# A change to a kernel

A Trainium2 kernel in raw Bass. Each change is traced through the code before it is run; then its result is given, and at the end why.

## The inputs

From the reference program:

~~~python
kernel_name = 'mk_vit_tower_d2_tok_img1024_r4_329e6b'
~~~

The reference program's inputs, by name, type and shape:

~~~text
x: float32 [32, 3, 96, 96]
L0_tok_ln1_g: float32 [768]
L0_tok_ln1_b: float32 [768]
L0_tok_W_proj: float32 [768, 256]
L0_tok_b_proj: float32 [256]
L0_tok_ln2_g: float32 [256]
L0_tok_ln2_b: float32 [256]
L0_tok_cls_token: float32 [1, 1, 256]
L0_tok_pos_emb: float32 [1, 37, 256]
L0_attn_W_Q: float32 [256, 256]
L0_attn_W_K: float32 [256, 256]
L0_attn_W_V: float32 [256, 256]
L0_attn_W_O: float32 [256, 256]
L0_attn_q_ln_w: float32 [16]
L0_attn_q_ln_b: float32 [16]
L0_attn_k_ln_w: float32 [16]
L0_attn_k_ln_b: float32 [16]
L0_attn_sparse_W_V: float32 [16, 16, 128]
L0_attn_sparse_W_O: float32 [16, 128, 16]
L0_ffn_gate_w: float32 [256, 8]
L0_ffn_w1: float32 [8, 256, 1024]
L0_ffn_b1: float32 [8, 1024]
L0_ffn_w2: float32 [8, 1024, 256]
L0_ffn_b2: float32 [8, 256]
L1_attn_W_DQ: float32 [256, 32]
L1_attn_b_DQ: float32 [32]
L1_attn_W_UQ: float32 [32, 1024]
L1_attn_b_UQ: float32 [1024]
L1_attn_W_DKV: float32 [256, 32]
L1_attn_b_DKV: float32 [32]
L1_attn_W_UK: float32 [32, 1024]
L1_attn_b_UK: float32 [1024]
L1_attn_W_UV: float32 [32, 1024]
L1_attn_b_UV: float32 [1024]
L1_attn_W_QR: float32 [32, 256]
L1_attn_b_QR: float32 [256]
L1_attn_W_KR: float32 [256, 32]
L1_attn_b_KR: float32 [32]
L1_attn_W_O: float32 [1024, 256]
L1_attn_b_O: float32 [256]
L1_ffn_router_w: float32 [16, 256]
L1_ffn_gate_up_proj: float32 [16, 256, 512]
L1_ffn_down_proj: float32 [16, 256, 256]
L1_ffn_shared_gate_w: float32 [1024, 256]
L1_ffn_shared_up_w: float32 [1024, 256]
L1_ffn_shared_down_w: float32 [256, 1024]
~~~

## The kernel

This version passes the check below. Parts that the changes do not touch are left out, as marked.

~~~python
import concourse.bass as bass
from concourse import mybir
from contextlib import ExitStack
F32 = mybir.dt.float32
BF16 = mybir.dt.bfloat16
I32 = mybir.dt.int32
U32 = mybir.dt.uint32
ALU = mybir.AluOpType
ACT = mybir.ActivationFunctionType
AX = mybir.AxisListType
P = 128
B, C, HW, PS = 32, 3, 96, 16
G = HW // PS
ED = 256
KC = ED // P
PD = C * PS * PS
PC = PD // P
NP = G * G
S = NP + 1
TOK = B * S
NT = 10
QP = 64
# ... lines 23 to 29 stand in the diff
E1, FF1, NT1, SF = 16, 256, 25, 1024
assert NT0 == (TOK + E0 * (P - 1)) // P and NT1 == (TOK + E1 * (P - 1)) // P
BLOCKS = [(0, 512), (512, 512), (1024, TOK - 1024)]
class Chain:
    def __init__(self, engine, sem, per=None):
        self.engine, self.sem, self.per, self.base, self.n = engine, sem, per, 0, 0
    def at(self, i):
        assert self.n in (0, self.per), (self.n, self.per)
        self.base, self.n = i * self.per, 0
    def did(self, ins):
        ins.then_inc(self.sem, 1)
        self.n += 1
    def wait(self):
        self.engine.wait_ge(self.sem, self.base + self.n)
def pipelined(engine, n, *stages):
    longest = max(delay for _, delay in stages)
    def step(at, r=None):
        for f, delay in stages:
            i = at - delay
            if r is not None:
                f(r * 2 + i, i % 2, r + i // 2)
            elif 0 <= i < n:
                f(i, i % 2, i // 2)
    first = (longest + 3) // 2
    for at in range(2 * first):
        step(at)
    with engine.Fori(first, n // 2) as r:
        step(0, r)
        step(1, r)
    for at in range(2 * (n // 2), n + longest):
        step(at)
def vit_tower(nc, a, out):
    ctx = ExitStack()
    with ctx:
        def sb(name, shape, dt=F32):
            return ctx.enter_context(nc.sbuf_tensor(name, shape, dt))[:]
        def sem(name):
            return ctx.enter_context(nc.semaphore(name))
        sorted_x = [nc.dram_tensor("sorted_x0", (NT0 * P, ED), F32, kind="Internal").ap(),
                    nc.dram_tensor("sorted_x1", (NT1 * P, ED), F32, kind="Internal").ap()]
        sorted_y = [nc.dram_tensor("sorted_y0", (NT0 * P, ED), F32, kind="Internal").ap(),
                    nc.dram_tensor("sorted_y1", (NT1 * P, ED), F32, kind="Internal").ap()]
        shuffled = nc.dram_tensor("shuffled", (HD0, S * H0, B), F32, kind="Internal").ap()
        h = sb("h", [P, NT, ED])
        xn = sb("xn", [P, NT, ED])
        xT = sb("xT", [P, KC, NT * P])
# ... lines 76 to 78 left out
        average = sb("average", [P, P])
        ones_row = sb("ones_row", [1, P])
        before = sb("before", [P, P], BF16)
# ... lines 82 to 85 left out
        eps_col = sb("eps_col", [P, 1])
# ... lines 87 to 158 left out
        raw = rawsq.take(QKR, 512)
        sq = rawsq.take(QKR, 512)
# ... lines 161 to 221 left out
        psum = ctx.enter_context(nc.psum_tensor("psum", [P, 8 * 512], F32))
        def bank(b, n=1):
            return psum[:, 512 * b:512 * (b + n)]
# ... lines 225 to 247 left out
        cls_pos = xn[0:32, NT - 1, :]
        loads["cls"] = [(h[0:32, NT - 1, :], pos[0, 0:1, :].broadcast_to((32, ED))),
                        (cls_pos, a["L0_tok_cls_token"][0, 0:1, :].broadcast_to((32, ED)))]
        def rows(name):
            return a[name].rearrange("(k p) e -> p k e", p=P)
        loads["attn0"] = [(wq_raw, rows("L0_attn_W_Q")), (wk_raw, rows("L0_attn_W_K")),
                          (wv_raw, rows("L0_attn_W_V")), (wo_raw, rows("L0_attn_W_O")),
                          (sparse_v[0:H0], a["L0_attn_sparse_W_V"]), (sparse_o[0:H0], a["L0_attn_sparse_W_O"])]
        loads["small"] = [(d[:, :],
                           a[n].rearrange("(q d o) -> q d o", q=1, o=1).broadcast_to((P // HD0, HD0, 1)))
                          for d, n in ((q_w, "L0_attn_q_ln_w"), (q_b, "L0_attn_q_ln_b"),
                                       (k_w, "L0_attn_k_ln_w"), (k_b, "L0_attn_k_ln_b"))]
        loads["small"] += [(gate_w0, rows("L0_ffn_gate_w")), (router1, a["L1_ffn_router_w"]), (b2, a["L0_ffn_b2"])]
        loads["small"] += [(b1_rows[:], a["L0_ffn_b1"].rearrange("e (c p) -> (e c) p", p=P))]
        row = lambda name: a[name].rearrange("(o e) -> o e", o=1)
        col = lambda name: a[name].rearrange("(d o) -> d o", o=1)
        loads["attn1"] = [
            (down_u[:, :, 0:DC], rows("L1_attn_W_DQ")), (down_u[:, :, 64:64 + DC], rows("L1_attn_W_DQ")),
            (down_k[:, :, 0:DC], rows("L1_attn_W_DKV")), (down_k[:, :, DC:2 * DC], rows("L1_attn_W_KR")),
            (bias_u[0:DC, :], col("L1_attn_b_DQ")), (bias_u[64:64 + DC, :], col("L1_attn_b_DQ")),
            (bias_k[0:DC, :], col("L1_attn_b_DKV")), (bias_k[DC:2 * DC, :], col("L1_attn_b_KR")),
            (uk_raw[0:DC, :], a["L1_attn_W_UK"]), (uk_raw[64:65, :], row("L1_attn_b_UK")),
            (uq_raw[0:DC, :], a["L1_attn_W_UQ"]), (uq_raw[DC:DC + 1, :], row("L1_attn_b_UQ")),
            (uv_raw[0:DC, :], a["L1_attn_W_UV"]), (uv_raw[DC:DC + 1, :], row("L1_attn_b_UV")),
            (qr_raw[0:DC, :, DC:2 * DC], a["L1_attn_W_QR"].rearrange("c (h r) -> c h r", h=H1)),
            (qr_raw[DC:DC + 1, :, DC:2 * DC], row("L1_attn_b_QR").rearrange("o (h r) -> o h r", h=H1)),
            (wo1_raw, rows("L1_attn_W_O"))]
        w1v = w1.rearrange("p (e k f) -> p e k f", e=E0, k=KC)
        w2v = w2.rearrange("p (e c n) -> p e c n", e=E0, n=ED)
        W1 = a["L0_ffn_w1"].rearrange("e (k p) f -> p e k f", p=P)
        W2 = a["L0_ffn_w2"].rearrange("e (c p) n -> p e c n", p=P)
        loads["w1"] = [(w1v[:, e], W1[:, e]) for e in range(E0)]
        loads["w2"] = [(w2v[:, e], W2[:, e]) for e in range(E0)]
        guv = gate_up.rearrange("p (e k f) -> p e k f", e=E1, k=KC)
        dv = down.rearrange("p (e c n) -> p e c n", e=E1, n=ED)
        GU = a["L1_ffn_gate_up_proj"].rearrange("e (k p) f -> p e k f", p=P)
        DN = a["L1_ffn_down_proj"].rearrange("e (c p) n -> p e c n", p=P)
        loads["gate_up"] = [(guv[:, e], GU[:, e]) for e in range(E1)]
        loads["down"] = [(dv[:, 2 * e:2 * e + 2], DN[:, 2 * e:2 * e + 2]) for e in range(E1 // 2)]
        loads["shared"] = [(g_raw, rows("L1_ffn_shared_gate_w")), (up_raw, rows("L1_ffn_shared_up_w")),
                           (d_raw, rows("L1_ffn_shared_down_w"))]
        load_sem = {name: sem(f"ld_{name}") for name in loads}
        def arrived(engine, name, n=None):
            engine.wait_ge(load_sem[name], 16 * (len(loads[name]) if n is None else n))
# ... lines 292 to 298 stand in the diff
         bias2_mm,
         lat_mm, lat_ready, keys_mm, keys_ready, at1_zeroed, u_ready, lk_ready, lv_mm, lv_ready,
         s1_mm, s1_taken, p1_exp, p1_sum, p1_norm, t1_mm, pT1_ready, c1_mm, c1_taken, o1_mm, bias_added,
         w_mm, w_ready, shg_mm, shu_mm, silu_ready, sT_ready, sho_mm, sho_taken, stored, xscaled) = [sem(n) for n in """
# ... lines 303 to 309 stand in the diff
         bias2_mm
         lat_mm lat_ready keys_mm keys_ready at1_zeroed u_ready lk_ready lv_mm lv_ready
         s1_mm s1_taken p1_exp p1_sum p1_norm t1_mm pT1_ready c1_mm c1_taken o1_mm bias_added
         w_mm w_ready shg_mm shu_mm silu_ready sT_ready sho_mm sho_taken stored xscaled""".split()]
        rows_loaded = [[sem(f"rows_loaded{l}{s}") for s in range(2)] for l in range(2)]
        rows_mm = [sem(f"rows_mm{l}") for l in range(2)]
        rowsT_ready = [sem(f"rowsT_ready{l}") for l in range(2)]
        hid_mm = [sem(f"hid_mm{l}") for l in range(2)]
        hid_ready = [sem(f"hid_ready{l}") for l in range(2)]
        hidT_mm = [sem(f"hidT_mm{l}") for l in range(2)]
        hidT_ready = [sem(f"hidT_ready{l}") for l in range(2)]
        y_mm = [sem(f"y_mm{l}") for l in range(2)]
        y_ready = [sem(f"y_ready{l}") for l in range(2)]
        y_stored = [[sem(f"y_stored{l}{s}") for s in range(2)] for l in range(2)]
        experts_done = sem("experts_done")
        spread, reshuffled, tile_order = sem("spread"), sem("reshuffled"), sem("tile_order")
        def to_tiles(c):
            y = yT[:, c, :].rearrange("p (n b) -> p n b", b=B)
            o = ctxT[:, c, :].rearrange("p (n b) -> p n b", b=B)
            yield (o[:, 0:4 * G, :].rearrange("p (t j) b -> p t j b", j=4),
                   y[:, 1:1 + 4 * G, :].rearrange("p (j t) b -> p t j b", j=4))
            late_o = o[:, 4 * G:6 * G, :].rearrange("p (u w r) b -> p w u r b", w=2, r=2)
            late_y = y[:, 1 + 4 * G:1 + 6 * G, :].rearrange("p (r w u) b -> p w u r b", r=2, w=2)
            for w in range(2):
                yield late_o[:, w], late_y[:, w]
            yield o[:, S - 1, :], y[:, 0, :]
        gathered = [sem(f"gathered{t}") for t in range(NT)]
        silu1, mixed = sem("silu1"), sem("mixed")
        QK = [(which, c, n) for which in range(2) for c in range(KC) for n in range(len(BLOCKS))]
        SCALE0, SCALE1 = HD0 ** -0.5, (DK + DC) ** -0.5
        PREP = ["q", "k", "v", "woT", "uk0", "uk1", "uq", "uv", "keyT", "mix", "router", "woe", "b1", "valO",
                "bias_o"]
        PREP_AT = 5
        MIX = PREP.index("mix")
        def prep_done(n):
            return 1 + n + 1 - (n >= MIX)
        NCUT = 9
        def halves(n):
            return [(0, 5), (5, NT)] if n else [(0, G), (G, NT)]
        e_of = [E0, E1]
        nt_of = [NT0, NT1]
        block = ctx.enter_context(nc.Block())
        @block.sync
        def _(sp):
# ... lines 354 to 375 left out
            sp.wait_ge(q_norm, len(QK) // 2)
            sp.wait_ge(k_norm, len(QK) // 2)
# ... lines 378 to 419 left out
        def _(pool):
# ... lines 421 to 426 left out
            ch.wait()
            for v, at in ((bias_u, DC), (bias_u, 64 + DC), (bias_k, 2 * DC)):
                ch.did(pool.affine_select(out=v[:], in_=v[:], pattern=[[0, 1]], compare_op=ALU.not_equal,
                                          fill=1.0, base=-at, channel_multiplier=1))
                ch.wait()
            pool.memset(ones_row[:], 1.0).then_inc(prep_zeroed, 1)
            def select(v, pattern, op, fill, base, mult):
                ch.did(pool.affine_select(out=v, in_=v, pattern=pattern, compare_op=op, fill=fill, base=base,
                                          channel_multiplier=mult))
                ch.wait()
            ch.did(pool.memset(ident[:], 0.0))
            ch.did(pool.memset(block16[:], 1.0))
            ch.did(pool.memset(ones16[:], 1.0))
            ch.did(pool.memset(before[:], 1.0))
            ch.did(pool.memset(lower_e[:], 1.0))
            ch.did(pool.memset(eps_col[:], EPS))
            ch.wait()
            select(ident[:], [[-1, P]], ALU.not_equal, 1.0, 0, 1)
            select(block16[:], [[-16, 8], [0, 16]], ALU.is_ge, 0.0, 0, 1)
            select(block16[:], [[16, 8], [0, 16]], ALU.is_ge, 0.0, 15, -1)
            select(before[:], [[1, P]], ALU.is_gt, 0.0, 0, -1)
            select(lower_e[:], [[1, E1], [-1, E1]], ALU.is_gt, 0.0, 0, 0)
            ch.did(pool.iota(iota_e[:], pattern=[[1, 34]], base=0, channel_multiplier=0,
                             allow_small_or_imprecise_dtypes=True))
            ch.did(pool.iota(thresholds[:], pattern=[[P, NT]], base=0, channel_multiplier=0,
                             allow_small_or_imprecise_dtypes=True))
            ch.wait()
            pool.sem_inc(consts_ready, 1)
            arrived(pool, "pos")
            arrived(pool, "proj")
            hp = h[:, 0:NCUT, :]
            pool.tensor_tensor(out=hp, in0=hp, in1=ln2_b.rearrange("p (o e) -> p o e", o=1)
                               .broadcast_to((P, NCUT, ED)), op=ALU.add).then_inc(pos_ready, 1)
            arrived(pool, "cls")
            pool.tensor_tensor(out=h[0:32, NT - 1, :], in0=h[0:32, NT - 1, :], in1=cls_pos, op=ALU.add)\
                .then_inc(pos_ready, 1)
            pool.wait_ge(embedded, 1)
            pool.wait_ge(prep_out, prep_done(len(PREP) - 1))
            for v in (q_ring, xv, v_ring, p_ring):
                last = pool.memset(v, 0.0)
                ch.did(last)
            ch.wait()
            pool.sem_inc(at0_zeroed, 1)
            for v, (which, c, bl) in enumerate(QK):
# ... lines 471 to 476 stand in the diff
                                       op=ALU.mult).then_inc(k_norm, 1)
            pool.wait_ge(khead_ready, 1 + len(QK) // 2)
            ln_tok = xT.rearrange("p k (n b) -> p k b n", b=B)
            def front(i, s, k):
                pool.wait_ge(v_mm, i)
                for k in range(KC):
                    ins = pool.tensor_copy(xv[:, s, k, :].rearrange("p (j n) -> p j n", j=2)[:, :, 0:S],
                                           ln_tok[:, k, bass.ds(i * 2, 2), 0:S])
                    ins.then_inc(xv_ready, 1)
                pool.wait_ge(s_mm, i)
                for c in range(KC):
                    pool.tensor_tensor(
                        out=k_ring[s][:, c],
                        in0=kn[:, c, bass.ds(i * 2, 2), :].rearrange("p j (o n) -> p j o n", o=1)
                        .broadcast_to((P, 2, 4, S)),
                        in1=k_of[:].rearrange("p (o h q) -> p o h q", o=1, q=1).broadcast_to((P, 2, 4, S)),
                        op=ALU.mult).then_inc(k_ready, 1)
            def back(i, s, k):
                pool.wait_ge(p_sum, i + 1)
                pv = p_ring[:, s, :, 0:S]
                pool.tensor_tensor(out=pv, in0=pv, in1=sm[:, s, :].rearrange("p (g o) -> p g o", o=1)
                                   .broadcast_to((P, 16, S)), op=ALU.mult).then_inc(p_norm, 1)
            pipelined(pool, PAIRS, (front, 0), (back, 1))
            def scatter(l):
                pool.wait_ge(slots_ready, l + 1)
                pool.wait_ge(zero_stored, 16 * 7)
                for t in range(NT):
                    n = P if t < NT - 1 else B
                    pool.indirect_dma_start(
                        out=sorted_x[l], out_offset=bass.IndirectOffsetOnAxis(
                            ap=slot[0:n, l, t:t + 1].bitcast(U32), axis=0),
                        in_=xn[0:n, t, :], in_offset=None).then_inc(scattered, 16)
            def store_rows(l):
                ys = sorted_y[l].rearrange("(t p) e -> p t e", p=P)
                def store(i, s, k):
                    pool.wait_ge(y_ready[l], i + 1)
                    pool.dma_start(ys[:, bass.ds(i, 1), :], rows_out[l][:, s:s + 1, :]).then_inc(y_stored[l][s], 16)
                pipelined(pool, nt_of[l], (store, 0))
            def gather(l):
                for s in range(2):
                    pool.wait_ge(y_stored[l][s], 16 * ((nt_of[l] + 1 - s) // 2))
                pool.wait_ge(scattered, 16 * NT * (l + 1))
                for t in range(NT):
                    n = P if t < NT - 1 else B
# ... lines 521 to 552 left out
        def _(act):
            def evacuated(sems, dst, src, **kw):
                ins = act.activation(dst, src, ACT.Copy)
# ... lines 556 to 558 left out
            def ln1_deviation(n, t0, t1):
                act.wait_ge(ln1_stats, n + 1)
                act.activation(sd[:, t0:t1], meanvar[:, t0:t1, 1], ACT.Sqrt, bias=eps_col[:, 0:1])\
# ... lines 562 to 581 left out
                elif what == "keyT":
                    evacuated(prep_out, keyT[:].rearrange("p a (r n) -> p (a r) n", r=2)[:, :, 0:DC + 1],
                              src[:, 0:H1 * (DC + 1)].rearrange("p (g n) -> p g n", g=H1))
                elif what == "valO":
                    evacuated(prep_out, two(valO[:]), src)
                elif what == "bias_o":
                    evacuated(prep_out, bias_o[:], src[:, 0:ED])
            def ln2_deviation(n, t0, t1):
                act.wait_ge(ln2_stats, n + 1)
                act.activation(sd[:, t0:t1], meanvar[:, t0:t1, 1], ACT.Sqrt, bias=eps_col[:, 0:1])\
                   .then_inc(ln2_sd, 1)
            ln1_deviation(0, 0, G)
            for t in range(NCUT):
                act.wait_ge(patch_mm, t + 1)
                if t >= 2:
                    act.wait_ge(z_mm, t - 1)
                act.activation(patchT[:, t % 2].rearrange("p c n -> p (c n)"),
                               bank(2 * (t % 2), 2)[:, 0:PD], ACT.Copy).then_inc(patchT_ready, 1)
                if t == 2:
                    ln1_deviation(1, G, NCUT)
                if t == NCUT - 1:
                    ln2_deviation(0, 0, G)
                if t >= PREP_AT:
                    for n in range(2 * (t - PREP_AT), 2 * (t - PREP_AT) + 2):
                        prep_out_of_psum(n)
            ln2_deviation(1, G, NCUT)
            def deviation(n, half):
                t0, t1 = halves(n)[half]
                act.wait_ge(ln_stats, 2 * n + half + 1)
                act.activation(sd[:, t0:t1], meanvar[:, t0:t1, 1], ACT.Sqrt, bias=eps_col[:, 0:1])\
                   .then_inc(ln_sd, 1)
            def layernorm(n):
                for half, (t0, t1) in enumerate(halves(n)):
                    if n or half:
                        deviation(n, half)
                    for t in range(t0, t1):
                        act.wait_ge(xT_mm, NT * n + t + 1)
                        act.activation(xT[:, :, P * t:P * t + P],
                                       bank(t % 3)[:, 0:KC * P].rearrange("p (k n) -> p k n", k=KC),
                                       ACT.Copy).then_inc(xT_ready, 1)
            deviation(0, 0)
            for n in range(2 * (NCUT - PREP_AT), len(PREP)):
                prep_out_of_psum(n)
            layernorm(0)
# ... lines 626 to 651 stand in the diff
                act.wait_ge(s_mm, i)
                for half in range(2):
                    r = slice(64 * half, 64 * half + 64)
                    act.activation(q_ring[r, s, :, :, QP * half:QP * half + S],
                                   qn[r, :, bass.ds(i * 2, 2), :], ACT.Identity,
                                   scale=q_w[r, 0:1], bias=q_b[r, 0:1]).then_inc(q_ready, 1)
            def values(i, s, k):
                act.wait_ge(v_mm, i + 2)
                act.wait_ge(c_mm, i)
                for half in range(2):
                    for j in range(2):
                        cols = lambda v: v.rearrange("p (g two d) -> p g two d", two=2, d=HD0)[:, :, half, :]
                        act.activation(cols(v_ring[64 * half:64 * half + 64, s, j, :]),
                                       cols(bank(6)[64 * j:64 * j + 64, 0:ED]), ACT.Copy).then_inc(v_ready, 1)
            def exps(i, s, k):
                act.wait_ge(s_taken, i + 2)
                pv = p_ring[:, s, :, 0:S]
                act.activation(pv, pv, ACT.Exp, scale=SCALE0).then_inc(p_exp, 1)
            def back(i, s, k):
                act.wait_ge(t_mm, i + 2)
                act.wait_ge(c_mm, i)
                act.activation(pT[s], bank(4, 2).rearrange("p (g n) -> p g n", n=QP)[:, :, 0:S], ACT.Copy)\
                   .then_inc(pT_ready, 1)
            pipelined(act, PAIRS, (back, 3), (queries, 0), (values, 1), (exps, 1))
            act.wait_ge(reshuffled, 16 * H0 // HEADS)
            for dst, src in to_tiles(0):
                act.activation(dst, src, ACT.Copy).then_inc(tile_order, 1)
            layernorm(1)
            act.wait_ge(top_ready, 1)
            act.activation(logits[:, :, 0:E0], logits[:, :, 0:E0], ACT.Exp).then_inc(gate_ready, 1)
            for n in range(3):
                act.wait_ge(ohT_mm, n + 1)
                m = min(4, NT - 4 * n)
                act.activation(onehotT[0:E0, 4 * n:4 * n + m, :].rearrange("p t n -> p (t n)"),
                               bank(5 + n)[0:E0, 0:P * m], ACT.Copy).then_inc(ohT_ready, 1)
            act.wait_ge(slots_ready, 1)
            def xfront(i, s, k):
                act.wait_ge(rows_mm[0], i + 2)
                act.activation(rowsT[0][:, s], bank(0)[:, 0:KC * P].rearrange("p (k n) -> p k n", k=KC), ACT.Copy)\
                   .then_inc(rowsT_ready[0], 1)
            def xback(i, s, k):
                e = act.value_load(tile_e[0:1, 0, bass.ds(i, 1)], min_val=0, max_val=E0 - 1)
                act.wait_ge(hidT_mm[0], i + 2)
                act.wait_ge(y_mm[0], i)
                b1f = b1T[:, :, :].rearrange("p e c -> p (e c)")
                for c in range(FF0 // P):
                    act.activation(hidT[0][:, s, c, :], bank(4, 2)[:, P * c:P * c + P], ACT.Gelu,
                                   bias=b1f[:, bass.ds(e * (FF0 // P) + c, 1)]).then_inc(hidT_ready[0], 1)
# ... lines 700 to 703 left out
            for which in range(2):
                for c0, n in BLOCKS:
                    act.wait_ge(lat_mm, v + 1)
                    if which == 0:
                        dst = lat_u.rearrange("p b n -> p n b")[:, c0 // B:(c0 + n) // B, :]
                    else:
                        dst = lat_k.rearrange("p (b n) -> p n b", n=S)[:, c0 // B:(c0 + n) // B, :]
                    act.activation(dst, bank(v % 2)[:, 0:n].rearrange("p (n b) -> p n b", b=B), ACT.Identity,
                                   bias=(bias_k if which else bias_u)[:, 0:1]).then_inc(lat_ready, 1)
                    v += 1
            for v in range(12):
                c0, n = BLOCKS[v % 3]
                act.wait_ge(keys_mm, v + 1)
                act.activation(keys[:, v // 3, c0:c0 + n], bank(2 + v % 2)[:, 0:n], ACT.Copy).then_inc(keys_ready, 1)
            def queries1(i, s, k):
                act.wait_ge(s1_mm, i)
                for half in range(2):
                    r = slice(64 * half, 64 * half + 64)
                    act.activation(u_ring[r, s, :, QP * half:QP * half + QP],
                                   lat_u[r, bass.ds(i * 2, 2), :], ACT.Copy).then_inc(u_ready, 1)
            def values1(i, s, k):
                act.wait_ge(lv_mm, i + 2)
                act.wait_ge(c1_mm, i)
                for half in range(2):
                    for j in range(2):
                        act.activation(lat_v[64 * half:64 * half + 64, s, j, DC * half:DC * half + DC],
                                       bank(6)[64 * j:64 * j + 64, 0:DC], ACT.Copy).then_inc(lv_ready, 1)
# ... lines 731 to 734 left out
            def back1(i, s, k):
                act.wait_ge(t1_mm, i + 2)
                act.wait_ge(c1_mm, i)
                act.activation(pT1[s], bank(4).rearrange("p (g r n) -> p g r n", g=4, n=QP)[:, :, :, 0:S], ACT.Copy)\
# ... lines 739 to 743 left out
            for v in range(12):
# ... lines 745 to 749 left out
                act.activation(dst, bank(v % 2), ACT.Copy).then_inc(w_ready, 1)
            def silus(bl):
                n = BLOCKS[bl][1]
# ... lines 753 to 758 left out
            def xfront1(i, s, k):
                act.wait_ge(rows_mm[1], i + 2)
                act.activation(rowsT[1][:, s], bank(0)[:, 0:KC * P].rearrange("p (k n) -> p k n", k=KC), ACT.Copy)\
# ... lines 762 to 766 left out
            def xback1(i, s, k):
                act.wait_ge(hidT_mm[1], i + 2)
                act.wait_ge(y_mm[1], i)
                act.activation(hidT[1][:, s, 0:2, :].rearrange("p c n -> p (c n)"), bank(4)[:, 0:2 * P], ACT.Copy)\
# ... lines 771 to 775 left out
        def _(dve):
# ... lines 777 to 785 left out
            ch.did(dve.tensor_scalar(average[:], blk, 1.0 / HD0, None, ALU.mult))
            ch.wait()
            dve.tensor_tensor(out=centre[:], in0=ident[:], in1=average[:], op=ALU.subtract).then_inc(averages_ready, 1)
# ... lines 789 to 856 left out
                    ln1(G, NCUT)
                if t == G - 1:
                    dve.wait_ge(ln1_sd, 2)
                    ch.did(dve.reciprocal(rstd[:, G:NCUT], sd[:, G:NCUT]))
                    ch.wait()
                if t + 1 < NCUT:
                    norm1(t + 1)
                take_z(t - 1)
                if t >= 2:
                    z_stats(t - 2)
                if t == G - 3 or t == G - 2:
                    head_sums(t - (G - 3))
                if t == NCUT - 1:
                    dve.wait_ge(patch_ready, G)
                    ln2(0, G)
            embed(0, G, 1)
            z_stats(NCUT - 2)
            take_z(NCUT - 1)
            z_stats(NCUT - 1)
            ln2(G, NCUT)
            dve.wait_ge(prep_mm, 1 + PREP.index("mix") + 1)
            dve.scalar_tensor_tensor(out=blockM, in0=bank(7 - PREP.index("mix") % 2)[:, 0:P], scalar=1.0 / (P * P),
                                     in1=blk, op0=ALU.mult, op1=ALU.mult).then_inc(mixed, 1)
            def embed_rest(t0, t1):
                if t0:
                    embed(G, NCUT, 2)
                    dve.sem_inc(embedded, 1)
            arrived(dve, "small")
            dve.tensor_tensor(out=k_of[:], in0=block16[:, 0:4, 0], in1=block16[:, 4:8, 0], op=ALU.add)\
               .then_inc(khead_ready, 1)
            def layernorm(n, bring=None):
                for half, (t0, t1) in enumerate(halves(n)):
                    if bring:
                        bring(t0, t1)
                    for t in range(t0, t1):
                        ch.did(dve.bn_stats(stats[:, t, 0, :], h[:, t, :]))
                    ch.wait()
                    for t in range(t0, t1):
                        last = dve.bn_aggr(meanvar[:, t, :], stats[:, t, 0, :])
                    last.then_inc(ln_stats, 1)
                    dve.wait_ge(ln_sd, 2 * n + half + 1)
                    ch.did(dve.reciprocal(rstd[:, t0:t1], sd[:, t0:t1]))
                    ch.wait()
                    for t in range(t0, t1):
# ... lines 901 to 907 stand in the diff
                    part = kn[:, c].rearrange("p b n -> p n b")[:, c0 // B:(c0 + n) // B, :]
                    dve.tensor_scalar(part, part, k_w[:, 0:1], k_b[:, 0:1], ALU.mult, ALU.add)\
                       .then_inc(khead_ready, 1)
                    continue
# ... lines 912 to 917 stand in the diff
                parts = []
                n0 = c0 // B
                for t in range(n0 // 4, (n0 + n // B) // 4):
                    q0 = 4 * t - n0
                    if t < G:
                        parts.append((seq[:, 1 + t:1 + t + 3 * G + 1:G, :], q0, 4))
                    else:
                        for j1 in range(2):
                            at = 1 + 4 * G + G // 2 * j1 + t - G
                            parts.append((seq[:, at:at + G + 1:G, :], q0 + 2 * j1, 2))
                if n0 + n // B == S:
                    parts.append((seq[:, 0:1, :], S - 1 - n0, 1))
                for q, (d, q0, m) in enumerate(parts):
                    ins = dve.tensor_tensor(out=d, in0=r3[:, q0:q0 + m, :], in1=s3[:, q0:q0 + m, :], op=ALU.mult)
                ins.then_inc(q_norm, 1)
            chf = Chain(dve, sem("dve_chain_max0"), 1)
            chs = Chain(dve, sem("dve_chain_sum0"), 1)
            dve.wait_ge(at0_zeroed, 1)
            def fmax(i, s, k):
                chf.at(i)
                dve.wait_ge(s_mm, i + 2)
                sc = bank(2 * s, 2).rearrange("p (j n) -> p j n", j=2)[:, :, 0:8 * S]\
                    .rearrange("p j (g n) -> p j g n", n=S)
                chf.did(dve.tensor_reduce(mx[:, s, :], sc, axis=AX.X, op=ALU.max))
                chf.wait()
                dve.wait_ge(t_mm, i)
                dve.tensor_tensor(out=p_ring[:, s, :, 0:S].rearrange("p (j g) n -> p j g n", j=2), in0=sc,
                                  in1=mx[:, s, :].rearrange("p (j g o) -> p j g o", j=2, o=1)
                                  .broadcast_to((P, 2, 8, S)), op=ALU.subtract).then_inc(s_taken, 1)
            def fctx(i, s, k):
                dve.wait_ge(c_mm, i + 2)
                dve.tensor_copy(ctxT.rearrange("p c (n b) -> p c b n", b=B)[:, :, bass.ds(i * 2, 2), :],
                                bank(7)[:, 0:4 * S].rearrange("p (c j n) -> p c j n", c=2, j=2)).then_inc(c_taken, 1)
            def fsum(i, s, k):
                chs.at(i)
                dve.wait_ge(p_exp, i + 1)
                chs.did(dve.tensor_reduce(sm[:, s, :], p_ring[:, s, :, 0:S], axis=AX.X, op=ALU.add))
                chs.wait()
                dve.reciprocal(sm[:, s, :], sm[:, s, :]).then_inc(p_sum, 1)
            pipelined(dve, PAIRS, (fmax, 0), (fctx, 2), (fsum, 0))
            def add_heads(made, taken):
                def bring(t0, t1):
                    for t in range(t0, t1):
                        dve.wait_ge(made, t + 1)
# ... lines 962 to 1094 left out
            def shared_hidden(bl):
                n = BLOCKS[bl][1]
# ... lines 1097 to 1104 left out
            def shared_out(bl):
                c0, n = BLOCKS[bl]
                for t in range(c0 // P, (c0 + n + P - 1) // P):
# ... lines 1108 to 1131 left out
        def _(pe):
            def product(dst, terms):
                for n, (l, r) in enumerate(terms):
                    last = pe.matmul(dst, l, r, start=n == 0, stop=n == len(terms) - 1)
                return last
# ... lines 1137 to 1141 left out
            product(bank(6)[:, 0:ED], [(ln1_b[:, c:c + 1].broadcast_to((P, P)), w_proj[:, c, :]) for c in range(PC)]
# ... lines 1143 to 1145 left out
            def prep_step(n):
# ... lines 1147 to 1195 left out
                elif what == "bias_o":
                    last = product(b[:, 0:ED], [(uvT[:, hd, DC:DC + 1].broadcast_to((P, P)), wo1_raw[:, hd, :])
# ... lines 1198 to 1204 left out
                        last = pe.matmul(b[:, ED * m:ED * m + ED], blockM, woT[:, m, :], start=True, stop=True)
                last.then_inc(prep_mm, 1)
            pe.wait_ge(folded, 1)
            for t in range(NCUT + 1):
                if t < NCUT:
                    pe.wait_ge(patch_ready, t + 1)
                    if t >= 2:
                        pe.wait_ge(patchT_ready, t - 1)
                    for c in range(PC):
                        last = pe.transpose(bank(2 * (t % 2), 2)[:, P * c:P * c + P], patch[:, t % 2, P * c:P * c + P],
                                            ident[:])
                    last.then_inc(patch_mm, 1)
                if t:
                    u = t - 1
                    pe.wait_ge(patchT_ready, u + 1)
                    if u >= 2:
                        pe.wait_ge(z_taken, u - 1)
                    product(bank(4 + u % 2)[:, 0:ED], [(patchT[:, u % 2, c, :], wg_proj[:, c, :]) for c in range(PC)])\
                        .then_inc(z_mm, 1)
                if t >= PREP_AT:
                    for n in range(2 * (t - PREP_AT), 2 * (t - PREP_AT) + 2):
                        prep_step(n)
            for n in range(2 * (NCUT + 1 - PREP_AT), len(PREP)):
                prep_step(n)
            def layernorm(n, router=None):
                def route_tile(t):
                    if router is not None:
                        pe.wait_ge(xT_ready, NT * n + t + 1)
                        E = router.shape[2]
                        last = product(bank(3)[:, E * t:E * t + E], [(xT[:, k, P * t:P * t + P], router[:, k, :])
                                                                     for k in range(KC)])
                        if t == NT - 1:
                            last.then_inc(logits_mm, 1)
                for t in range(NT):
                    pe.wait_ge(xn_ready, NT * n + t + 1)
                    if t >= 3:
                        pe.wait_ge(xT_ready, NT * n + t - 2)
                    for k in range(KC):
                        last = turned(bank(t % 3)[:, P * k:P * k + P], xn[:, t, P * k:P * k + P])
                    last.then_inc(xT_mm, 1)
                    if t >= 2:
                        route_tile(t - 2)
                route_tile(NT - 2)
                route_tile(NT - 1)
# ... lines 1249 to 1270 stand in the diff
                pe.wait_ge(xv_ready, i * 2 + 2)
                pe.wait_ge(v_ready, i * 4)
                product(bank(6)[:, 0:ED], [(xv[:, s, c, :], vT[:, c, :]) for c in range(KC)]).then_inc(v_mm, 1)
                pe.wait_ge(q_ready, i * 2 + 2)
                pe.wait_ge(k_ready, i * 2 + 2)
                pe.wait_ge(s_taken, i)
                for j in range(2):
                    for c in range(KC):
                        last = pe.matmul(bank(2 * s + j)[:, 4 * S * c:4 * S * c + 4 * S], q_ring[:, s, c, j, :],
                                         k_ring[s][:, c, j, :, :], start=True, stop=True)
                last.then_inc(s_mm, 1)
            def turn0(i, s, k):
                pe.wait_ge(p_norm, i + 1)
                pe.wait_ge(pT_ready, i)
                for g in range(8):
                    last = turned(bank(4, 2)[:, P * g:P * g + P], p_ring[:, s, 2 * g:2 * g + 2, :]
                                  .rearrange("p g n -> p (g n)"))
                last.then_inc(t_mm, 1)
            def context0(i, s, k):
                pe.wait_ge(pT_ready, i + 1)
                pe.wait_ge(v_ready, i * 4 + 4)
                pe.wait_ge(c_taken, i)
                for g in range(8):
                    j, c, pair = g // 4, g // 2 % 2, g % 2
                    for half in range(2):
                        r = 32 * (half * 2 + pair)
                        heads = c * 4 + half * 2 + pair
                        last = pe.matmul(bank(7)[r:r + 32, (2 * c + j) * S:(2 * c + j) * S + S],
                                         v_ring[:, s, j, 32 * heads:32 * heads + 32], pT[s][:, 2 * g + half, :],
                                         start=True, stop=True)
                last.then_inc(c_mm, 1)
            pipelined(pe, PAIRS, (turn0, 2), (scores0, 0), (context0, 2))
            pe.wait_ge(c_taken, PAIRS)
            def heads_out(tokens, w, done, before_):
                for t in range(NT):
                    m = P if t < NT - 1 else B
                    if t >= 4:
                        pe.wait_ge(o_taken, before_ + t - 3)
                    product(bank(4 + t % 4)[0:m, 0:ED], [(tokens(c, t), w[:, c, :]) for c in range(2)])\
                        .then_inc(done, 1)
            pe.wait_ge(tile_order, 8)
            heads_out(lambda c, t: ctxT[:, c, P * t:P * t + (P if t < NT - 1 else B)], woe, o_mm, 0)
            layernorm(1, gate_w0)
            def turn_shared_weights():
# ... lines 1315 to 1364 left out
            def hidden0(i, s, k):
                e = expert["hidden"]
                pe.wait_ge(rowsT_ready[0], i + 1)
                for half in range(2):
                    pe.wait_ge(hid_ready[0], i * 2 + half)
                    product(bank(2 + half), [(rowsT[0][:, s, c, :], w1[:, bass.ds(e * (KC * FF0) + FF0 * c + 512 * half, 512)])
# ... lines 1371 to 1377 left out
            def out0(i, s, k):
# ... lines 1379 to 1381 left out
                product(bank(6)[:, 0:ED], [(hidT[0][:, s, c, :], w2[:, bass.ds(e * (FF0 // P * ED) + ED * c, ED)])
# ... lines 1383 to 1390 left out
            for w in (down_u, down_k):
                for c0, n in BLOCKS:
                    if v >= 2:
                        pe.wait_ge(lat_ready, v - 1)
                    product(bank(v % 2)[:, 0:n], [(w[:, k, :], xT[:, k, c0:c0 + n]) for k in range(KC)])\
# ... lines 1396 to 1398 left out
            for v in range(12):
                c0, n = BLOCKS[v % 3]
                if v >= 2:
                    pe.wait_ge(keys_ready, v - 1)
                pe.matmul(bank(2 + v % 2)[:, 0:n], keyT[:, v // 3, :], lat_k[:, c0:c0 + n], start=True, stop=True)\
# ... lines 1404 to 1437 left out
            def shared_block(bl):
                c0, n = BLOCKS[bl]
                for f in range(SF // P):
# ... lines 1441 to 1443 left out
                    product(bank(v % 2)[:, 0:n], [(gT[:, k, P * f:P * f + P], xT[:, k, c0:c0 + n]) for k in range(KC)])\
# ... lines 1445 to 1447 left out
                    product(bank(2 + v % 2)[:, 0:n], [(upT[:, k, P * f:P * f + P], xT[:, k, c0:c0 + n])
# ... lines 1449 to 1451 left out
                for t in range(c0 // P, (c0 + n + P - 1) // P):
# ... lines 1453 to 1455 left out
                    product(bank(4 + t % 4)[0:m, 0:ED], [(sT[:, f, P * t - c0:P * t - c0 + m], dT[:, f, :])
# ... lines 1457 to 1461 left out
            def hidden1(i, s, k):
# ... lines 1463 to 1465 left out
                product(bank(2 + s), [(rowsT[1][:, s, c, :], gate_up[:, bass.ds(e * (KC * 2 * FF1) + 2 * FF1 * c, 2 * FF1)])
# ... lines 1467 to 1473 left out
            def out1(i, s, k):
# ... lines 1475 to 1477 left out
                product(bank(6)[:, 0:ED], [(hidT[1][:, s, c, :], down[:, bass.ds(e * (FF1 // P * ED) + ED * c, ED)])
# ... lines 1479 to 1497 left out
~~~

## The check

Each version is built for the chip and then run in the instruction-level simulator with its race detector on. The run must end, and the outputs must be finite and agree with the reference within bounds. A version can fail by a data race, a semaphore race, a deadlock, NaN or inf, wrong values, a read of memory that it has not written, or a refusal by the build. The simulator fills memory that was never written with NaN and refuses most reads of bytes that still belong to an earlier tile.

## Change 1, to the kernel above

~~~diff
--- before.py
+++ after.py
@@ -23,7 +23,7 @@
 PAIRS = B // 2
 HEADS = 8
 EPS = 1e-5
-QKR = 4
+QKR = 6
 H0, HD0 = 16, 16
 E0, FF0, NT0 = 8, 1024, 17
 H1, DK, DC = 8, 128, 32
@@ -292,7 +292,7 @@
         (prep_zeroed, consts_ready, averages_ready, prep_mm, prep_out, tiled_ready, folded, ln1_stats, ln1_sd,
          patch_ready, patch_mm, patchT_ready, z_mm, z_taken, ln2_stats, ln2_sd, pos_ready, embedded,
          ln_stats, ln_sd, xn_ready, xT_mm, xT_ready,
-         qk_mm, sq_ready, var_mm, log_ready, inverse_ready, q_norm, k_norm, khead_ready, at0_zeroed,
+         qk_mm, raw_ready, sq_ready, var_mm, log_ready, inverse_ready, q_norm, k_norm, khead_ready, at0_zeroed,
          xv_ready, v_mm, v_ready, q_ready, k_ready, s_mm, s_taken, p_exp, p_sum, p_norm, t_mm, pT_ready, c_mm,
          c_taken, o_mm, o_taken,
          logits_mm, top_ready, gate_ready, onehot_ready, rank_mm, slots_ready, zero_stored, scattered, ohT_mm, ohT_ready,
@@ -303,7 +303,7 @@
          prep_zeroed consts_ready averages_ready prep_mm prep_out tiled_ready folded ln1_stats ln1_sd
          patch_ready patch_mm patchT_ready z_mm z_taken ln2_stats ln2_sd pos_ready embedded
          ln_stats ln_sd xn_ready xT_mm xT_ready
-         qk_mm sq_ready var_mm log_ready inverse_ready q_norm k_norm khead_ready at0_zeroed
+         qk_mm raw_ready sq_ready var_mm log_ready inverse_ready q_norm k_norm khead_ready at0_zeroed
          xv_ready v_mm v_ready q_ready k_ready s_mm s_taken p_exp p_sum p_norm t_mm pT_ready c_mm
          c_taken o_mm o_taken
          logits_mm top_ready gate_ready onehot_ready rank_mm slots_ready zero_stored scattered ohT_mm ohT_ready
@@ -471,6 +471,7 @@
                 if which:
                     c0, n = BLOCKS[bl]
                     pool.wait_ge(inverse_ready, v + 1)
+                    pool.wait_ge(raw_ready, v + 1)
                     pool.tensor_tensor(out=kn[:, c].rearrange("p b n -> p n b")[:, c0 // B:(c0 + n) // B, :],
                                        in0=raw[:, v % QKR, 0:n].rearrange("p (n b) -> p n b", b=B),
                                        in1=sq[:, v % QKR, 0:n].rearrange("p (n b) -> p n b", b=B),
@@ -626,26 +627,26 @@
             def log_of(v):
                 n = BLOCKS[QK[v][2]][1]
                 act.wait_ge(var_mm, v + 1)
-                act.activation(sq[:, v % QKR, 0:n], bank(QKR + v % QKR)[:, 0:n], ACT.Ln, bias=eps_col[:, 0:1])\
+                act.activation(sq[:, v % QKR, 0:n], bank(4 + v % 4)[:, 0:n], ACT.Ln, bias=eps_col[:, 0:1])\
                    .then_inc(log_ready, 1)
             def inverse_of(v):
                 part = sq[:, v % QKR, 0:BLOCKS[QK[v][2]][1]]
                 act.wait_ge(log_ready, v + 1)
                 act.activation(part, part, ACT.Exp, scale=-0.5).then_inc(inverse_ready, 1)
-            for v in range(len(QK) + 3):
-                if v < len(QK):
+            ROW = len(BLOCKS)
+            for row in range(0, len(QK) + ROW, ROW):
+                for v in range(row, min(row + ROW, len(QK))):
                     n = BLOCKS[QK[v][2]][1]
-                    act.wait_ge(qk_mm, v + 1)
+                    act.wait_ge(raw_ready, v + 1)
                     if v >= QKR:
                         u = v - QKR
                         act.wait_ge(k_norm if QK[u][0] else q_norm, u % (len(QK) // 2) + 1)
-                    act.activation(raw[:, v % QKR, 0:n], bank(v % QKR)[:, 0:n], ACT.Copy).then_inc(sq_ready, 1)
-                if v >= 3:
-                    inverse_of(v - 3)
-                if v < len(QK):
-                    act.activation(sq[:, v % QKR, 0:n], bank(v % QKR)[:, 0:n], ACT.Square).then_inc(sq_ready, 1)
-                if 2 <= v < len(QK) + 2:
-                    log_of(v - 2)
+                    act.activation(sq[:, v % QKR, 0:n], raw[:, v % QKR, 0:n], ACT.Square).then_inc(sq_ready, 1)
+                if row:
+                    for v in range(row - ROW, row):
+                        log_of(v)
+                    for v in range(row - ROW, row):
+                        inverse_of(v)
             act.wait_ge(q_norm, len(QK) // 2)
             act.wait_ge(at0_zeroed, 1)
             def queries(i, s, k):
@@ -901,7 +902,20 @@
                         dve.tensor_scalar(xn[:, t, :], h[:, t, :], meanvar[:, t, 0:1], rstd[:, t:t + 1],
                                           ALU.subtract, ALU.mult).then_inc(xn_ready, 1)
             layernorm(0, embed_rest)
+            def raw_of(v):
+                n = BLOCKS[QK[v][2]][1]
+                dve.wait_ge(qk_mm, v + 1)
+                if v >= QKR:
+                    u = v - QKR
+                    dve.wait_ge(k_norm if QK[u][0] else q_norm, u % (len(QK) // 2) + 1)
+                dve.tensor_copy(raw[:, v % QKR, 0:n], bank(v % 4)[:, 0:n]).then_inc(raw_ready, 1)
+            ROW = len(BLOCKS)
+            for v in range(ROW):
+                raw_of(v)
             for v, (which, c, bl) in enumerate(QK):
+                if v % ROW == 0 and v + ROW < len(QK):
+                    for u in range(v + ROW, v + 2 * ROW):
+                        raw_of(u)
                 c0, n = BLOCKS[bl]
                 if which:
                     dve.wait_ge(k_norm, v - len(QK) // 2 + 1)
@@ -912,6 +926,7 @@
                 dve.wait_ge(inverse_ready, v + 1)
                 if v == 0:
                     dve.wait_ge(embedded, 1)
+                    dve.wait_ge(raw_ready, ROW)
                 r3 = raw[:, v % QKR, 0:n].rearrange("p (n b) -> p n b", b=B)
                 s3 = sq[:, v % QKR, 0:n].rearrange("p (n b) -> p n b", b=B)
                 seq = qn[:, c].rearrange("p b n -> p n b")
@@ -1249,22 +1264,22 @@
                 pe.wait_ge(xT_ready, NT * (n + 1))
             layernorm(0)
             pe.wait_ge(prep_out, prep_done(len(PREP) - 1))
-            for v in range(len(QK) + 2):
-                if v < len(QK):
+            ROW = len(BLOCKS)
+            for row in range(0, len(QK) + ROW, ROW):
+                for v in range(row, min(row + ROW, len(QK))):
                     which, c, bl = QK[v]
                     c0, n = BLOCKS[bl]
-                    if v >= QKR:
-                        pe.wait_ge(sq_ready, 2 * (v - QKR + 1))
+                    if v >= 4:
+                        pe.wait_ge(raw_ready, v - 3)
                     w = kT if which else qT
-                    product(bank(v % QKR)[:, 0:n], [(w[:, k, P * c:P * c + P], xT[:, k, c0:c0 + n]) for k in range(KC)])\
+                    product(bank(v % 4)[:, 0:n], [(w[:, k, P * c:P * c + P], xT[:, k, c0:c0 + n]) for k in range(KC)])\
                         .then_inc(qk_mm, 1)
-                if v >= 2:
-                    u = v - 2
+                for u in range(max(row - ROW, 0), row):
                     n = BLOCKS[QK[u][2]][1]
-                    pe.wait_ge(sq_ready, 2 * (u + 1))
-                    if u >= QKR:
-                        pe.wait_ge(log_ready, u - QKR + 1)
-                    pe.matmul(bank(QKR + u % QKR)[:, 0:n], average[:], sq[:, u % QKR, 0:n], start=True, stop=True)\
+                    pe.wait_ge(sq_ready, u + 1)
+                    if u >= 4:
+                        pe.wait_ge(log_ready, u - 3)
+                    pe.matmul(bank(4 + u % 4)[:, 0:n], average[:], sq[:, u % QKR, 0:n], start=True, stop=True)\
                       .then_inc(var_mm, 1)
             pe.wait_ge(log_ready, len(QK))
             def scores0(i, s, k):
~~~

### Trace

1. The hunks in order.
 - `QKR` goes from 4 to 6. `raw` and `sq` become 6 slots of 512 fp32 each, 12288 B per partition instead of 8192.
 - Semaphore `raw_ready` is added to both the tuple and the name string.
 - Pool: `raw_ready >= v+1` is added before the k multiply.
 - ACT: the PSUM copy into `raw` is removed, Square now reads `raw`, `log_of` reads `bank(4 + v % 4)`, and work runs in rows of 3.
 - DVE: `raw_of` copies `bank(v % 4)` to `raw`, one row ahead of the norms, and there is one extra wait at v == 0.
 - PE: banks are `v % 4` and `4 + u % 4`, the waits use `raw_ready`, and work is row grouped.

2. Sizes. `QK` has 2*2*3 = 12 entries and `ROW` = 3. `TOK` = 32*37 = 1184, so the blocks are 512, 512 and 160. Banks no longer depend on `QKR`: 0..3 and 4..7, all inside the eight. The two tuple lines place `raw_ready` after `qk_mm` alike, so names and values match.

3. Does `rawsq` hold 24576 B instead of 16384 B, and does anything live there at the same time? The region's definition is in the left-out lines 87 to 158, so neither a total nor a neighbour can be formed. This stays as a risk. The printed part of the lifetime can still be checked (step 9).

4. PE by hand.
 - Row 0: products 0, 1, 2 in banks 0, 1, 2.
 - Row 3: v=3 in bank 3, v=4 waits `raw_ready` 1, v=5 waits 2; then u=0..2 wait `sq_ready` 1..3 and use banks 4, 5, 6.
 - Row 6: `raw_ready` 3, 4, 5; then u=3 (bank 7), u=4 with `log_ready` 1, u=5 with 2.
 - Row 9: `raw_ready` 6, 7, 8; then u=6..8 with `log_ready` 3, 4, 5.
 - Row 12: no products; u=9..11 with `log_ready` 6, 7, 8.

 Product v overwrites the bank of v-4, and `raw_ready >= v-3` means copy v-4 has completed. Variance u overwrites the bank that log u-4 read, and `log_ready >= u-3` covers it. Neither reuse can collide with its reader.

5. Can the three engines block each other? DVE does raw 0..2, then raw 3..5, which need `qk_mm` 6; PE gives that after `raw_ready` 2. ACT squares 0..2, then 3..5, with no `q_norm` wait because v < 6. PE gets `sq_ready` 3 and issues variances 0..2. ACT runs logs and inverses 0..2. DVE norms 0..2 then give `q_norm` 3.
 At v=3 DVE does raw 6..8: `qk_mm` 9 needs PE row 6, whose largest wait is `raw_ready` 5, already met. `q_norm` 1, 2, 3 are met. ACT squares 6..8 need `raw_ready` 9 and `q_norm` 3, both met. PE variances 3..5 need `sq_ready` 6 and `log_ready` 2. Inverses 3..5 follow, then norms 3..5.

6. The last trips. At v=6 DVE does raw 9..11, needing `qk_mm` 12 (PE waits up to `raw_ready` 8, met) and `q_norm` 4, 5, 6 (met). It then waits `k_norm` 1. ACT row 9 squares 9..11 with `raw_ready` 12 and `q_norm` 6, then logs 6..8 from variances 6..8. Pool needs `inverse_ready` 7 and `raw_ready` 7 and gives `k_norm` 1. DVE at v=9 skips `raw_of`, since 12 < 12 is false. ACT row 12 finishes logs and inverses 9..11. The chain drains completely.

7. Could a raw slot be overwritten while it is still read? Raw 6 takes slot 0. Its readers are Square 0 on ACT and norm 0 on DVE. `q_norm >= 1` comes from the norm, which waited on `inverse_ready` 1, which follows log 0, variance 0 and Square 0. Norm 0 is several instructions with the increment on the last. The Trainium skill's PSUM page states that the VectorE queue is strict FIFO, and the increment fires on completion of the last one. Raw 11 takes slot 5 under `q_norm` 6. Pool reads slots 0..5 for v=6..11 and no `raw_of` writes them afterwards. `k_norm` is never chosen, because u is at most 5.

8. `sq` slots. Square 6 overwrites slot 0 after `q_norm` 1, so PE's read, log, inverse and the norm are behind it. `log_of` overwrites the square only after `var_mm` v+1, so PE has read it. `inverse_of` waits `log_ready` v+1 before reading ACT's own result. Square 3 before log 0 touches a different slot.

9. First writes into the region. DVE writes `raw` only after `qk_mm` 1. PE issues that product after `xT_ready` for all tiles and `prep_out` for every prep step but the mix. `xT_ready` also follows the last `xn_ready` of DVE, so DVE's embedding work is behind it. ACT's first `sq` write follows `raw_ready` 1. The old first writer had the same `qk_mm` wait. At the far end, SP waits `q_norm` 6 and `k_norm` 6, after every reader. The printed waits order the two ends of the region's use.

10. DVE reads its own copies: is there a wait? The Trainium skill's VectorE page says that the DRAIN after each op does not make a same-engine read after write safe, and that a semaphore does. At v=0 `raw_ready >= 3` covers slots 0..2. At v=3..5 no such wait is written, so is it a race? `dve.wait_ge(inverse_ready, v + 1)` stands before the reads, and inverse v follows Square v, which waited `raw_ready` v+1. Copy v is complete through that chain. Pool has both waits.

11. Handover of PSUM to attention. `scores0` writes banks 0..3, whose last readers are now DVE copies 8..11. PE waits `log_ready` 12; log 11 stands behind Square 11 on ACT, which waited `raw_ready` 12. Banks 4..7 were read by logs 8..11, which are complete. The removed ACT copy leaves no unguarded reader. At the start, bank 6 held the mix product read by DVE; variance 2 needs `sq_ready` 3, hence a DVE copy issued after that read. `turned` into banks 0..2 was evacuated before `xT_ready` 10.

12. Operands. `dve.tensor_copy` from fp32 PSUM to fp32 SBUF is a legal 1-input op. ACT Square from SBUF is legal, and the value equals the old PSUM read. `sq_ready` was counted twice per v and is now counted once, and the one printed consumer, PE, changed from `2*(u+1)` to `u+1`. `raw_ready` is raised by DVE only, so no count is ambiguous. `row` and `ROW` are local to the engine functions; the `row` lambda serves `loads`, outside them.

13. Weighing. Every printed wait closes with real counts, and values are unchanged. The riskiest new access is DVE's `raw_of(v)` overwriting slot v-6, closed by the `q_norm` wait inside `raw_of`. What remains is the unseen capacity and neighbours of `rawsq`. The forecast is that the version passes.

Verdict before the run: it passes the check (chance of passing: 85 in 100).

### Result

The version passed the check.

## Why change 1 passed

A near version failed with a data race:

~~~text
PsumBankConflict: PSUM bank conflict (core 0): Activation READ(psum) and the earlier DVE READ(psum) both use PSUM bank 0, partitions 0-31, and nothing orders them: the earlier instruction is DVE instruction #141 and engine Activation is only synchronized with DVE instructions through #140.
Prior Instruction I-2236 : DVE TensorCopy wait:S[qk_mm]>=1 out=[dt.float32@arena_set+18432:[[39936, 128], [1, 512]]] in=[dt.float32@psum_set:[[4096, 128], [1, 512]]]  update:S[raw_ready]++1
[cut]
~~~

From that version to this one:

~~~diff
--- before.py
+++ after.py
@@ -638,9 +638,9 @@
                 for v in range(row, min(row + ROW, len(QK))):
                     n = BLOCKS[QK[v][2]][1]
-                    act.wait_ge(qk_mm, v + 1)
+                    act.wait_ge(raw_ready, v + 1)
                     if v >= QKR:
                         u = v - QKR
                         act.wait_ge(k_norm if QK[u][0] else q_norm, u % (len(QK) // 2) + 1)
-                    act.activation(sq[:, v % QKR, 0:n], bank(v % 4)[:, 0:n], ACT.Square).then_inc(sq_ready, 1)
+                    act.activation(sq[:, v % QKR, 0:n], raw[:, v % QKR, 0:n], ACT.Square).then_inc(sq_ready, 1)
                 if row:
                     for v in range(row - ROW, row):
@@ -1271,5 +1271,4 @@
                     c0, n = BLOCKS[bl]
                     if v >= 4:
-                        pe.wait_ge(sq_ready, v - 3)
                         pe.wait_ge(raw_ready, v - 3)
                     w = kT if which else qT
~~~

The easiest place to break was the PSUM read of the fresh product. `raw_of` makes DVE read `bank(v % 4)` after `qk_mm`. ACT must square the same values.

In the near version ACT waited `act.wait_ge(qk_mm, v + 1)` and squared `bank(v % 4)[:, 0:n]`. Both engines then read one bank on the same signal. The message names exactly this pair: an Activation PSUM read, and the DVE TensorCopy waiting `S[qk_mm]>=1` on bank 0, with Activation synchronized only through DVE #140.

Here ACT waits `act.wait_ge(raw_ready, v + 1)` and reads `raw[:, v % QKR, 0:n]` in SBUF. DVE is therefore the only reader of the product banks, and the copy has completed before the square reads it. PE consequently needs only `pe.wait_ge(raw_ready, v - 3)` before reusing a bank; the dropped `sq_ready` wait had protected ACT's bank read.

The rule is on the Trainium skill's PSUM page: two engines on one bank and quadrant at once collide, reads against reads included. The message applies it to two reads that nothing orders. The kernel before the change had both reads on ACT, in one engine's order. The near version was not run on a chip; the skill page gives error 1004 and mostly wrong reads for such an overlap.

The trace in hindsight. The forecast was right. Step 4 decided bank reuse, and steps 5 and 6 the absence of a deadlock; recounting gives the same `raw_ready`, `sq_ready` and `log_ready` values. Steps 1 and 12 note that Square reads `raw` in SBUF, but step 12 judges only operand legality and equal values. No step asks whether ACT and DVE could read one product bank together, the fault one edit away; step 13 ranks the reuse of slot v-6 as riskiest instead. Steps 3 and 13 left the size and neighbours of `rawsq` open because those lines are left out; the pass settles that the build accepts 24576 B and that the simulator finds no race there.

To carry over. When a PSUM evacuation moves from one engine to another, list every remaining reader of that bank by engine: two readers on different engines, released by the same matmul semaphore and on one bank and quadrant, need an order between them, or the second must read the SBUF copy after its completion signal.
